# A change to a kernel

A Trainium2 kernel in Tile for eight cores. Each change is traced through the code before it is run; then its result is given, and at the end why.

## The inputs

From the reference program:

~~~python
kernel_name = 'mk_sandwich_d1_jaxref_r4_9164ea'
~~~

The reference program's inputs, by name, type and shape, before any split over the cores:

~~~text
L0_attn_x: bfloat16 [8, 512, 512]
L0_attn_w_qkv: bfloat16 [512, 1536]
L0_attn_w_o: bfloat16 [512, 512]
L0_ffn_ln1_w: bfloat16 [512]
L0_ffn_ln2_w: bfloat16 [512]
L0_ffn_kv_d_w: bfloat16 [512, 128]
L0_ffn_q_d_w: bfloat16 [512, 128]
L0_ffn_k_u_w: bfloat16 [128, 256]
L0_ffn_v_u_w: bfloat16 [128, 512]
L0_ffn_q_u_w: bfloat16 [128, 256]
L0_ffn_rope_k_w: bfloat16 [512, 256]
L0_ffn_rope_q_w: bfloat16 [128, 256]
L0_ffn_o_w: bfloat16 [512, 512]
L0_ffn_sh_gate: bfloat16 [512, 256]
L0_ffn_sh_up: bfloat16 [512, 256]
L0_ffn_sh_down: bfloat16 [256, 512]
L0_ffn_r_gate: bfloat16 [7, 512, 256]
L0_ffn_r_up: bfloat16 [7, 512, 256]
L0_ffn_r_down: bfloat16 [7, 256, 512]
L0_ffn_router_w: bfloat16 [512, 7]
L0_ffn_router_b: bfloat16 [7]
~~~

## The kernel

This version passes the check below. Parts that the changes do not touch are left out, as marked.

~~~python
import numpy as np
import ml_dtypes
import concourse.bass as bass
from concourse import mybir
from concourse.libnrt import PhysicalAddress, get_dma_mask_from_physical, logical_to_physical_core_id
AF = mybir.ActivationFunctionType
ALU = mybir.AluOpType
BF = mybir.dt.bfloat16
F32 = mybir.dt.float32
NB = 4
NH = 16
LAT_PE, LAT = 215.0, 130.0
SUM_LO, SUM_HI = 2.0 ** -80, 2.0 ** 80
LIMITS = {"g": 3, "s": 4, "gu": 2, "y": 2}
RESERVE = {"g": 1, "gu": 1, "y": 1}
BIAS = {"DVE": 300.0}
WINDOW = 40.0
STAGE = {
    "ln1": (344, 437, 345, 362),
    "qk": (196, -174, 124, 1310),
    "v": (258, 866, 157, -234),
    "a1": (-2127, 39, 1011, 37),
    "wo": (890, 595, 594, 860),
    "lat": (-62, 859, 452, 400),
    "a2": (-2197, 260, 83, -2198),
    "wo2": (845, 29, 341, 380),
    "rt": (-140, 195, 252, 250),
    "x1": (251, 1309, 261, 195),
    "side": (1727, 1327, 775, 438),
    "moe": (441, 889, 1212, 1503),
}
class Buf:
    def __init__(self, make, cls=None):
        self.make, self.cls, self.tile, self.slot = make, cls, None, None
        self.writers, self.readers, self.left = [], [], 0
    @property
    def t(self):
        if self.tile is None:
            self.tile = self.make()
        return self.tile
    def __getitem__(self, k):
        return self.t[k]
class Sched:
    def __init__(self, limits):
        self.ops, self.limits = [], limits
    def op(self, eng, dur, reads, writes, fn, prio=0.0):
        if not isinstance(eng, (list, tuple)):
            eng, dur, fn = [eng], [dur], [fn]
        i = len(self.ops)
        preds = set()
        for b in reads:
            preds.update(b.writers)
        for b in writes:
            preds.update(b.readers)
        for b in set(reads) | set(writes):
            b.left += 1
        for b in reads:
            b.readers.append(i)
        for b in writes:
            b.writers.append(i)
        preds.discard(i)
        self.ops.append((eng, dur, preds, list({*reads, *writes}), fn, prio))
        return i
    def run(self):
# ... lines 65 to 67 left out
        npred = [len(o[2]) for o in ops]
        for i, o in enumerate(ops):
            for p in o[2]:
                succ[p].append(i)
# ... lines 72 to 77 left out
        while avail:
            cands = []
            res = dict(RESERVE, s=4 if any(b.cls == "s" and b.slot is None for i in avail for b in ops[i][3]) else 0)
            for i in avail:
                eng, dur, preds, bufs, fn, prio = ops[i]
                est = ready_t[i]
                ok, need = True, {}
                for b in bufs:
                    if b.cls is not None and b.slot is None:
                        need[b.cls] = need.get(b.cls, 0) + 1
                for c, k in need.items():
                    sl = slots.get(c, [])
                    if c in used:
                        if c in ("gu", "y"):
                            held = sum(max(used[d], res[d]) for d in used if d != c)
                        else:
                            held = sum(used.values()) - used[c]
                        sl = banks if used[c] + k <= self.limits[c] and held + used[c] + k <= 8 else []
                    if len(sl) < k:
                        ok = False
# ... lines 98 to 112 left out
            for b in bufs:
                if b.cls is not None and b.slot is None:
                    sl = banks if b.cls in used else slots[b.cls]
                    sl.remove(min(sl))
                    b.slot = True
                    if b.cls in used:
                        used[b.cls] += 1
                b.left -= 1
                if b.left == 0 and b.cls is not None:
                    (banks if b.cls in used else slots[b.cls]).append(end + LAT)
                    if b.cls in used:
                        used[b.cls] -= 1
            for j in succ[i]:
                pe = ops[j][0][0] == "PE"
                lat = 2000.0 if eng == "SP" else 0.0 if (eng == "PE" and pe) else LAT_PE if eng == "PE" or pe else LAT
                ready_t[j] = max(ready_t[j], end + lat)
                npred[j] -= 1
# ... lines 130 to 136 left out
class Direct:
    def __init__(self):
        self.limits = {}
    def op(self, eng, dur, reads, writes, fn, prio=0.0):
        (fn[0] if isinstance(fn, list) else fn)()
def input_shard_spec():
    return {"L0_attn_x": (("core_a", "core_b", "hbm"), None, None)}
def _tables():
    bf = ml_dtypes.bfloat16
    ident = np.eye(128, dtype=np.float32)
    t = np.arange(512, dtype=np.float32)
    def tab(hd):
        inv = (1.0 / 10000.0 ** (np.arange(0, hd, 2, dtype=np.float32) / hd)).astype(np.float32)
        ang = np.outer(inv, t).astype(np.float32)
        return np.cos(ang), np.sin(ang)
    c, s = tab(32)
    cos1 = np.tile(np.concatenate([c, c], 0), (4, 1))
    sin1 = np.tile(np.concatenate([s, s], 0), (4, 1))
    c, s = tab(16)
    one, zero = np.ones((16, 512), np.float32), np.zeros((16, 512), np.float32)
    cos2 = np.tile(np.concatenate([one, c, c], 0), (4, 1))
    sin2 = np.tile(np.concatenate([zero, s, s], 0), (4, 1))
    p1 = np.zeros((128, 128), np.float32)
    p2 = np.zeros((128, 128), np.float32)
    for h in range(4):
        b = 32 * h
        for i in range(16):
            p1[b + 16 + i, b + i] = -1.0
            p1[b + i, b + 16 + i] = 1.0
        for i in range(8):
            p2[b + 24 + i, b + 16 + i] = -1.0
            p2[b + 16 + i, b + 24 + i] = 1.0
    e = np.zeros((4, 128, 128), np.float32)
    for j in range(8):
        odd, r, c0 = j // 4, 16 * j, 32 * (j % 4) + 16
        for i in range(16):
            e[odd, r + i, c0 + i] = 1.0
        for i in range(8):
            e[2 + odd, r + 8 + i, c0 + i] = -1.0
            e[2 + odd, r + i, c0 + 8 + i] = 1.0
    cosu, sinu = np.tile(np.concatenate([c, c], 0), (8, 1)), np.tile(np.concatenate([s, s], 0), (8, 1))
    small = np.concatenate([ident, p1, p2, *e], 1).astype(bf)
    big = np.concatenate([cos1, sin1, cos2, sin2, cosu, sinu], 1).astype(bf)
    return small, big
def kernel(tc, ins, outs):
    nc = tc.nc
    V, A, G, PE = nc.vector, nc.scalar, nc.gpsimd, nc.tensor
    x_in = ins["L0_attn_x"][0]
    EPS = 1e-5
    SC = float(1.0 / np.sqrt(32.0))
    small_np, big_np = _tables()
    small_d = nc.inline_tensor(small_np, name="c_small")
    big_d = nc.inline_tensor(big_np, name="c_big")
    out = outs[0]
    with (
        tc.sbuf_pool(name="w", bufs=1) as wp,
        tc.sbuf_pool(name="act", bufs=2) as ap,
        tc.sbuf_pool(name="pp", bufs=6) as ppool,
        tc.sbuf_pool(name="al", bufs=1) as al,
        tc.psum_pool(name="ps", bufs=1) as ps,
    ):
        S = Sched(dict(LIMITS))
        def keep(t):
            b = Buf(None)
            b.tile = t
            return b
        def load(dst, src, bytes_, buf, dst_tile=None):
            S.op("SP", max(385.0, bytes_ / 330.0), [], [buf], lambda: nc.sync.dma_start(out=dst, in_=src), -1000.0)
        x_t = [wp.tile([128, 512], BF, name=f"x{b}") for b in range(NB)]
        small = wp.tile([128, 896], BF, name="small")
        big = al.tile([128, 4, 512], BF, name="big", offset=16384)
        wqkv = [al.tile([128, 4, 512], BF, name=f"wqkv{i}", offset=4096 * i) for i in range(3)]
        wo1 = al.tile([128, 4, 512], BF, name="wo1", offset=20480)
        lnw = wp.tile([128, 2, 4], BF, name="lnw")
        wlat_r = al.tile([128, 4, 256], BF, name="wlat_r", offset=12288)
        wrk_r = al.tile([128, 4, 256], BF, name="wrk_r", offset=14336)
        wku_r = wp.tile([128, 3, 256], BF, name="wku_r")
        wvu = wp.tile([128, 512], BF, name="wvu")
        wo2 = al.tile([128, 4, 512], BF, name="wo2", offset=24576)
        wrt = wp.tile([128, 4, 7], BF, name="wrt")
        rbb = wp.tile([128, 7], BF, name="rbb")
        wgu = [wp.tile([128, 4, 512], BF, name=f"wgu{e}") for e in range(8)]
        wdn = [wp.tile([128, 2, 512], BF, name=f"wdn{e}") for e in range(8)]
        mhalf = wp.tile([128, 2], F32, name="mhalf")
        iota8 = wp.tile([128, 8], F32, name="iota8")
        lnwf = wp.tile([128, 2, 4], F32, name="lnwf")
        vaug = [[wp.tile([128, NH, 33], BF, name=f"vaug{a}_{b}") for b in range(NB)] for a in range(2)]
        wlat = wp.tile([128, 4, 256], BF, name="wlat")
        wrk = al.tile([128, 4, 256], BF, name="wrk", offset=28672)
        tabu = al.tile([128, 2, 512], BF, name="tabu", offset=30720)
        wku = wp.tile([128, NH, 32], BF, name="wku")
        wq2 = wp.tile([128, NH, 32], BF, name="wq2")
        ident, P1, P2 = small[:, 0:128], small[:, 128:256], small[:, 256:384]
        spread = lambda i: small[:, 384 + 128 * i:512 + 128 * i]
        X = [keep(t) for t in x_t]
        SMALL, SMALL2, TAB = keep(small), keep(small), [keep(big), keep(big), keep(tabu)]
        WQKV = [keep(t) for t in wqkv]
        WO1, WO2, WVU, WRT, RBB, LNW = keep(wo1), keep(wo2), keep(wvu), keep(wrt), keep(rbb), keep(lnw)
        WLATR, WRKR, WKUR = keep(wlat_r), keep(wrk_r), [keep(wku_r) for _ in range(3)]
        WLAT, WRK, WKU, WQ2 = keep(wlat), keep(wrk), keep(wku), keep(wq2)
        WGU, WDN = [keep(t) for t in wgu], [keep(t) for t in wdn]
        MHALF, IOTA, LNWF = keep(mhalf), keep(iota8), keep(lnwf)
        VA = [[keep(vaug[a][b]) for b in range(NB)] for a in range(2)]
        K1 = 1024
        wq_v = ins["L0_attn_w_qkv"].rearrange("(k p) c -> p k c", p=128)
        rows = lambda n: ins["L0_ffn_" + n].rearrange("(k p) c -> p k c", p=128)
        load(x_t[0][:], x_in[0:128, :], 128 * K1, X[0])
        load(small[:, 0:256], small_d[:, 0:256], 64 * K1, SMALL)
        load(wqkv[0][:], wq_v[:, :, 0:512], 512 * K1, WQKV[0])
        load(x_t[1][:], x_in[128:256, :], 128 * K1, X[1])
        load(big[:, 0:2, :], big_d[:, 0:1024].rearrange("p (a t) -> p a t", a=2), 256 * K1, TAB[0])
        load(wqkv[1][:], wq_v[:, :, 512:1024], 512 * K1, WQKV[1])
        load(x_t[2][:], x_in[256:384, :], 128 * K1, X[2])
        load(wqkv[2][:], wq_v[:, :, 1024:1536], 512 * K1, WQKV[2])
        load(x_t[3][:], x_in[384:512, :], 128 * K1, X[3])
        load(wo1[:], ins["L0_attn_w_o"].rearrange("(k p) c -> p k c", p=128), 512 * K1, WO1)
        load(lnw[:, 0, :], ins["L0_ffn_ln1_w"].rearrange("(k p) -> p k", p=128), 1, LNW)
        load(lnw[:, 1, :], ins["L0_ffn_ln2_w"].rearrange("(k p) -> p k", p=128), 1, LNW)
        load(wlat_r[:, :, 0:128], rows("kv_d_w"), 128 * K1, WLATR)
        load(wlat_r[:, :, 128:256], rows("q_d_w"), 128 * K1, WLATR)
        load(wrk_r[:], rows("rope_k_w"), 256 * K1, WRKR)
        load(small[:, 256:896], small_d[:, 256:896], 160 * K1, SMALL2)
        load(tabu[:], big_d[:, 2048:3072].rearrange("p (a t) -> p a t", a=2), 256 * K1, TAB[2])
        for i, n in enumerate(("k_u_w", "q_u_w", "rope_q_w")):
            load(wku_r[:, i, :], ins["L0_ffn_" + n][:, :], 64 * K1, WKUR[i])
        load(big[:, 2:4, :], big_d[:, 1024:2048].rearrange("p (a t) -> p a t", a=2), 256 * K1, TAB[1])
        load(wvu[:], ins["L0_ffn_v_u_w"][:, :], 128 * K1, WVU)
        load(wo2[:], rows("o_w"), 512 * K1, WO2)
        load(wrt[:], rows("router_w"), 8 * K1, WRT)
        load(rbb[:], ins["L0_ffn_router_b"][:].partition_broadcast(128), 1, RBB)
        for e in range(8):
            gs, us, ds_ = ((ins["L0_ffn_sh_" + n] if e == 0 else ins["L0_ffn_r_" + n][e - 1]) for n in ("gate", "up", "down"))
            load(wgu[e][:, :, 0:256], gs.rearrange("(k p) c -> p k c", p=128), 256 * K1, WGU[e])
            load(wgu[e][:, :, 256:512], us.rearrange("(k p) c -> p k c", p=128), 256 * K1, WGU[e])
            load(wdn[e][:], ds_.rearrange("(k p) c -> p k c", p=128), 256 * K1, WDN[e])
        both = ["DVE", "Pool"]
        def pool(dur, reads, writes, fn, prio):
            S.op("Pool", dur, reads, writes, fn, prio)
        pool(60, [], [MHALF], lambda: G.memset(mhalf[:], -0.5), -1)
        warm = wp.tile([128, 512], BF, name="warm")
        WARM = keep(warm)
        S.op("DVE", 200, [], [WARM], lambda: V.memset(warm[:], 0.0), -5)
        pwarm = Buf(lambda: ps.tile([128, 512], F32, name="pwarm", tag="bank", bufs=8), "g")
        for _ in range(8):
            S.op("PE", 427, [WARM], [pwarm], lambda: PE.matmul(pwarm[:], warm[:, 0:128], warm[:], start=True, stop=True), -5)
        for a in range(2):
            for b in range(NB):
                pool(80, [], [VA[a][b]], lambda t=vaug[a][b]: G.memset(t[:, :, 32:33], 1.0), 50 + 200 * a + 10 * b)
        pool(300, [], [WKU], lambda: G.memset(wku[:, :, 16:32], 0.0), 60)
        pool(200, [], [IOTA], lambda: G.iota(iota8[:], pattern=[[1, 8]], base=0, channel_multiplier=0,
                                             allow_small_or_imprecise_dtypes=True), 300)
        pool(100, [LNW], [LNWF], lambda: G.tensor_copy(lnwf[:], lnw[:]), 60)
        for k in range(4):
            S.op(both, [200, 894], [WLATR, LNWF], [WLAT], [lambda k=k, E=E: E.tensor_scalar(
                wlat[:, k, :], wlat_r[:, k, :], lnwf[:, 0, k:k + 1], None, op0=ALU.mult) for E in (V, G)], 70)
        for k in range(4):
            S.op(both, [200, 894], [WRKR, LNWF], [WRK], [lambda k=k, E=E: E.tensor_scalar(
                wrk[:, k, :], wrk_r[:, k, :], lnwf[:, 0, k:k + 1], None, op0=ALU.mult) for E in (V, G)], 80)
        for i, (dst, B, o0) in enumerate(((wku, WKU, 0), (wq2, WQ2, 0), (wq2, WQ2, 16))):
            S.op(both, [150, 336], [WKUR[i]], [B], [lambda i=i, dst=dst, o0=o0, E=E: E.tensor_copy(
                dst[:, :, o0:o0 + 16], wku_r[:, i, :].rearrange("p (h c) -> p h c", h=NH)) for E in (V, G)], 85)
        tri = wp.tile([128, 128], BF, name="tri")
        TRI = keep(tri)
        pool(60, [], [TRI], lambda: G.memset(tri[:], 1.0), 55)
        pool(240, [TRI], [TRI], lambda: G.affine_select(
            tri[:], tri[:], pattern=[[1, 128]], base=0, channel_multiplier=-1, compare_op=ALU.is_ge, fill=0.0), 55)
        GROUP = {"xT": ("T4", 6), "a1_oTs": ("T4", 6), "a2_oTs": ("T4", 6), "yT": ("T4", 6),
                 "xn": ("TK", 5), "hn": ("TK", 5), "o": ("TK", 5), "QT": ("QT", 5), "QT2": ("QT", 5)}
        def sb(name, shape, dt, bufs):
            pool = ppool if name.startswith("pt") else ap
            tag, bufs = GROUP.get(name, (name, bufs))
            S.limits.setdefault(tag, bufs)
            return Buf(lambda: pool.tile(list(shape), dt, name=name, tag=tag, bufs=bufs), tag)
        def pst(name, cls, shape=(128, 512), dt=F32):
            return Buf(lambda: ps.tile(list(shape), dt, name=name, tag="bank", bufs=8), cls)
        def per_block(name, shape, dt):
            return [keep(wp.tile(shape, dt, name=f"{name}{b}")) for b in range(NB)]
        KT = per_block("KT", [128, 4, 128], BF), per_block("KTb", [128, 4, 128], BF)
        U = per_block("U", [128, 512], F32)
        CSH = per_block("CSH", [128, 1], F32)
        H = per_block("H", [128, 512], F32)
        HT = per_block("HT", [128, 4, 128], BF)
        WT = per_block("WT", [128, 8], BF)
        OUT = [keep(wp.tile([128, 520 if b == 2 else 512], BF, name=f"OUT{b}")) for b in range(NB)]
        REC = wp.tile([128, 2, NB, NH], F32, name="REC")
        OUTP = [[keep(OUT[b].t) for _ in range(1 + (b == 3))] for b in range(NB)]
        RB, SAFE = [], False
        NPIECE = [1, 1, 1, 2]
        def rstd_of(src, sl, scale, bias, name, prio, on=("DVE", "Pool")):
            t = sb(name + "_t", [128, 1], F32, 4)
            r = sb(name + "_r", [128, 1], F32, 4)
            S.op(on, [75, 151], [src], [t], [lambda E=E: E.tensor_scalar(
                t[:], src[:, sl], scale, bias, op0=ALU.mult, op1=ALU.add) for E in (V, G)], prio)
            S.op("Pool", 510, [t, MHALF], [r], lambda: G.tensor_tensor(r[:], t[:], mhalf[:, 0:1], op=ALU.pow), prio)
            return r
        def stats(src, name, prio):
            st = sb(name + "_st", [128, 6], F32, 4)
            mv = sb(name + "_mv", [128, 2], F32, 4)
            S.op("DVE", 602, [src], [st], lambda: V.bn_stats(st[:], src[:]), prio)
            S.op("DVE", 75, [st], [mv], lambda: V.bn_aggr(mv[:], st[:]), prio)
            return mv
        def transpose4(src, name, prio, flat=lambda t: t[:]):
            pt = pst(name, "g", (128, 4, 128), BF)
            def f():
                for k in range(4):
                    PE.transpose(pt[:, k, :], flat(src)[:, 128 * k:128 * (k + 1)], ident)
            S.op("PE", 264, [src, SMALL], [pt], f, prio)
            return pt
        def copy4(src, name, prio, shape=(128, 4, 128), bufs=4):
            d = sb(name, shape, BF, bufs)
            n = int(np.prod(shape[1:]))
            S.op(["ACT", "DVE"], [50 + n * 0.834, 65 + n * 1.05], [src], [d], [lambda: A.copy(d[:], src[:]), lambda: V.tensor_copy(d[:], src[:])], prio)
            return d
        def rope(pq, a, b, dst, name, prio):
            qb = sb("qb", [128, 4, 128], BF, 4)
            S.op("ACT", 478, [pq], [qb], lambda: A.copy(qb[:], pq[:]), prio)
            pr = pst(name + "_rot", "g", (128, 4, 128))
            S.op("PE", 263, [qb, SMALL if a == 0 else SMALL2], [pr], lambda: PE.matmul(
                pr[:].rearrange("p a t -> p (a t)"), P1 if a == 0 else P2,
                qb[:].rearrange("p a t -> p (a t)"), start=True, stop=True), prio)
            cosb = big[:, 2 * a, 128 * b:128 * (b + 1)].unsqueeze(1).to_broadcast([128, 4, 128])
            sinb = big[:, 2 * a + 1, 128 * b:128 * (b + 1)].unsqueeze(1).to_broadcast([128, 4, 128])
            t1 = sb("t1", [128, 4, 128], BF, 3)
            t2 = sb("t2", [128, 4, 128], BF, 4)
            S.op(both, [335, 1107], [qb, TAB[a]], [t1], [lambda E=E: E.tensor_mul(t1[:], qb[:], cosb) for E in (V, G)], prio)
            S.op("DVE", 602, [pr, TAB[a]], [t2], lambda: V.tensor_mul(t2[:], pr[:], sinb), prio)
            S.op("DVE", 335, [t1, t2], [dst], lambda: V.tensor_add(dst[:], t1[:], t2[:]), prio)
        def attention(a, b, q, name, prio):
            nk = b + 1
            nh = {1: 4, 2: 2, 3: 1, 4: 1}[nk]
            ptiles = {}
            if nh == 4:
                groups = [[4 * t + r for t in range(4)] for r in range(4)]
            elif nh == 2:
                groups = [[4 * t + r for t in (2 * th, 2 * th + 1)] for th in range(2) for r in range(4)]
            else:
                groups = [[h] for h in range(NH)]
            o = sb("o", [128, NH, 32], BF, 4)
            def scores(quad):
                sps = [pst("s", "s", (128, nh, nk, 128)) for _ in quad]
                def f():
                    for i in range(nh):
                        for kb in range(nk):
                            for hs, sp in zip(quad, sps):
                                t, r = hs[i] // 4, hs[i] % 4
                                PE.matmul(sp[:, i, kb, :], KT[a][kb][32 * r:32 * r + 32, t, :],
                                          q[32 * r:32 * r + 32, t, :], start=True, stop=True)
                S.op("PE", 220 + nh * nk * 66, [q] + [KT[a][kb] for kb in range(nk)], sps, f, prio)
                for g0 in (0, 2):
                    pt = sb("pt", [128, 2 * nh, nk, 128], BF, 8)
                    def mask(lo, m, pt=pt):
                        d = lambda: pt[:, lo:lo + m, b, :]
                        S.op(both, [70 + m * 66, 124 + m * 114], [pt, TRI], [pt], [
                            lambda: V.tensor_mul(d(), d(), tri[:].unsqueeze(1).to_broadcast([128, m, 128])),
                            lambda: G.affine_select(d(), d(), pattern=[[0, m], [1, 128]], base=0,
                                                    channel_multiplier=-1, compare_op=ALU.is_ge, fill=0.0)], prio)
                    for j in range(2):
                        hs, sp = quad[g0 + j], sps[g0 + j]
                        S.op("ACT", 52 + nh * nk * 107, [sp], [pt], lambda pt=pt, sp=sp, j=j: A.activation(
                            pt[:, nh * j:nh * (j + 1), :, :], sp[:], AF.Exp, scale=SC), prio)
                        for i, h in enumerate(hs):
                            ptiles[h] = (pt, nh * j + i)
                        if nh > 1:
# ... lines 400 to 402 left out
            def safe_scores(hs, pt, i0):
                for i, h in enumerate(hs):
                    t, r = h // 4, h % 4
                    sp = pst("ss", "s", (128, nk, 128))
                    for kb in range(nk):
                        PE.matmul(sp[:, kb, :], q[32 * r:32 * r + 32, t, :], KT[a][kb][32 * r:32 * r + 32, t, :],
                                  start=True, stop=True)
                    sf, p = sb("f", [128, nk, 128], F32, 1), sb("sq", [128, nk, 128], BF, 1)
                    m = sb("ms", [128, 1], F32, 4)
                    A.copy(sf[:], sp[:])
                    G.affine_select(sf[:, b, :], sf[:, b, :], pattern=[[-1, 128]], base=0, channel_multiplier=1,
                                    compare_op=ALU.is_ge, fill=-3.0e38)
                    V.reduce_max(m[:], sf[:], axis=mybir.AxisListType.XY)
                    V.tensor_scalar(m[:], m[:], -SC, None, op0=ALU.mult)
                    A.activation(p[:], sf[:], AF.Exp, scale=SC, bias=m[:])
                    tp = pst("sT", "g", (128, nk, 128), BF)
                    for kb in range(nk):
                        PE.transpose(tp[:, kb, :], p[:, kb, :], ident)
                    V.tensor_copy(pt[:, i0 + i, :, :], tp[:])
                    ptiles[h] = (pt, i0 + i)
            def pv(po, h):
                pt, i = ptiles[h]
                def f():
                    for kb in range(nk):
                        PE.matmul(po[:, h % 8, :], pt[:, i, kb, :], VA[a][kb][:, h, :],
                                  start=(kb == 0), stop=(kb == nk - 1))
                S.op("PE", nk * 28, [pt] + [VA[a][kb] for kb in range(nk)], [po], f, prio)
            def norm(po, hf):
                rec = REC[:, a, b, 8 * hf:8 * hf + 8]
                rb = Buf(None)
                RB.append(rb)
                S.op("DVE", 115, [po], [rb], lambda: V.reciprocal(rec, po[:, :, 32]), prio)
                S.op("DVE", 335, [po, rb], [o], lambda: V.tensor_mul(
                    o[:, 8 * hf:8 * hf + 8, :], po[:, :, 0:32], rec.unsqueeze(2).to_broadcast([128, 8, 32])), prio)
            per_half = len(groups) // 2
            for hf in range(2):
                if nh == 4:
                    todo = groups if hf == 0 else []
                else:
                    todo = groups[hf * per_half:(hf + 1) * per_half]
                for i in range(0, len(todo), 4):
# ... lines 444 to 456 left out
        def proj512(lhs, w, W, name, prio):
            pp = pst(name, "g")
            def f(k0):
                for k in (k0, k0 + 1):
                    PE.matmul(pp[:], lhs[:, k, :], w[:, k, :], start=(k == 0), stop=(k == 3))
            S.op("PE", 526, [lhs, W], [pp], lambda: f(0), prio)
            S.op("PE", 526, [lhs, W, pp], [pp], lambda: f(2), prio)
            return pp
        def vcopy(pv, a, b, prio):
            S.op(["ACT", "DVE"], [478, 602], [pv], [VA[a][b]], [lambda f=f: f(
                VA[a][b][:, :, 0:32], pv[:].rearrange("p (h d) -> p h d", h=NH)) for f in (A.copy, V.tensor_copy)], prio)
        def pr(stage, b):
            return STAGE[stage][b]
        def chain(b):
# ... lines 471 to 474 left out
            S.op("DVE", 323, [X[b], mv, r], [xn], lambda: V.tensor_scalar(
                xn[:], X[b][:], mv[:, 0:1], r[:], op0=ALU.subtract, op1=ALU.mult), prio)
            xT = copy4(transpose4(xn, "xT_p", prio), "xT", prio)
            prio = pr("qk", b)
            def qk(pq, i, t):
                def f():
                    for k in range(4):
                        PE.matmul(pq[:, t, :], wqkv[i][:, k, 128 * t:128 * (t + 1)], xT[:, k, :],
                                  start=(k == 0), stop=(k == 3))
                S.op("PE", 264, [xT, WQKV[i]], [pq], f, prio)
            QT = sb("QT", [128, 4, 128], BF, 4)
# ... lines 486 to 498 left out
            S.op("DVE", 663, [pa, ra, X[b]], [U[b]], lambda: V.scalar_tensor_tensor(
                U[b][:], pa[:], ra[:], X[b][:], op0=ALU.mult, op1=ALU.add), prio)
# ... lines 501 to 508 left out
            S.op("DVE", 396, [U[b], mv2, r2], [y], lambda: V.tensor_scalar(
                y[:], U[b][:], mv2[:, 0:1], r2[:, 1:2], op0=ALU.subtract, op1=ALU.mult), prio)
# ... lines 511 to 518 left out
            def latf(j):
                for k in range(4):
                    PE.matmul(pl[:, j, :], wlat[:, k, 128 * j:128 * (j + 1)], yT[:, k, :],
                              start=(k == 0), stop=(k == 3))
# ... lines 523 to 526 left out
            def kr(u):
                for k in range(4):
                    PE.matmul(pu[:, u, :], wrk[:, k, 128 * u:128 * (u + 1)], yT[:, k, :], start=(k == 0), stop=(k == 3))
# ... lines 530 to 533 left out
                S.op("DVE", 335, [pu, TAB[2]], [tu[i]], lambda i=i: V.tensor_mul(
                    tu[i][:], pu[:], tabu[:, i, 128 * b:128 * (b + 1)].unsqueeze(1).to_broadcast([128, 2, 128])), prio)
            pk = pst("pk2", "g", (128, 4, 128))
            def kf():
                for t in range(4):
                    PE.matmul(pk[:, t, :], wku[:, 4 * t:4 * t + 4, :].rearrange("p h c -> p (h c)"), lat[:, 0, :],
                              start=True, stop=False)
                    for i in range(2):
                        PE.matmul(pk[:, t, :], spread(2 * i + t % 2), tu[i][:, t // 2, :], start=False, stop=(i == 1))
# ... lines 543 to 546 left out
            def qf():
                for t in range(4):
                    PE.matmul(pq2[:, t, :], wq2[:, 4 * t:4 * t + 4, :].rearrange("p h c -> p (h c)"), lat[:, 1, :],
                              start=True, stop=True)
# ... lines 551 to 560 left out
            S.op("DVE", 663, [y, irms, po], [H[b]], lambda: V.scalar_tensor_tensor(
                H[b][:], y[:], irms[:], po[:], op0=ALU.mult, op1=ALU.add), prio)
# ... lines 563 to 566 left out
            S.op("DVE", 396, [H[b], rr], [hn], lambda: V.tensor_scalar(hn[:], H[b][:], rr[:], None, op0=ALU.mult), prio)
            ht = transpose4(hn, "hT_p", prio)
            S.op("DVE", 602, [ht, LNWF], [HT[b]], lambda: V.tensor_mul(
                HT[b][:], ht[:], lnwf[:, 1, :].unsqueeze(2).to_broadcast([128, 4, 128])), prio)
            prio = pr("rt", b)
            prt = pst("prt", "g", (128, 7))
            def rf():
                for k in range(4):
                    PE.matmul(prt[:], HT[b][:, k, :], wrt[:, k, :], start=(k == 0), stop=(k == 3))
# ... lines 576 to 580 left out
            S.op("DVE", 76, [prt, RBB], [z], lambda: V.tensor_add(z[:], prt[:], rbb[:]), prio)
            S.op("ACT", 99, [z], [z], lambda: A.activation(z[:], z[:], AF.Exp, scale=-1.0), prio)
            S.op("DVE", 72, [z], [z], lambda: V.tensor_scalar(z[:], z[:], 1.0, None, op0=ALU.add), prio)
            S.op("Pool", 30, [], [s], lambda: G.memset(s[:, 7:8], -1.0), prio)
            S.op("DVE", 113, [z], [s], lambda: V.reciprocal(s[:, 0:7], z[:]), prio)
            S.op("DVE", 77, [s], [m8], lambda: V.max(m8[:], s[:]), prio)
            S.op("DVE", 77, [s, m8], [i8], lambda: V.max_index(i8[:], m8[:], s[:]), prio)
            S.op("DVE", 130, [m8], [den], lambda: V.tensor_scalar(den[:], m8[:, 0:1], m8[:, 1:2], 16.0, op0=ALU.add, op1=ALU.mult), prio)
            S.op("DVE", 75, [den], [den], lambda: V.reciprocal(den[:], den[:]), prio)
            S.op("DVE", 130, [m8, den], [wn], lambda: V.tensor_scalar(wn[:], m8[:, 0:2], den[:], None, op0=ALU.mult), prio)
            S.op("Pool", 125, [i8], [i8f], lambda: G.tensor_copy(i8f[:], i8[:, 0:2]), prio)
            for j in range(2):
                S.op("Pool", 363, [i8f, wn, IOTA], [w2], (lambda j=j: G.tensor_scalar(
                    w2[:, j, :], iota8[:], i8f[:, j:j + 1], wn[:, j:j + 1], op0=ALU.is_equal, op1=ALU.mult)), prio)
            S.op("Pool", 157, [w2], [WT[b]], lambda: G.tensor_add(WT[b][:], w2[:, 0, :], w2[:, 1, :]), prio)
        def moe(b):
            prio = pr("moe", b)
            WB = sb("WB", [128, 8, 128], BF, 2)
            S.op("Pool", 80, [], [WB], lambda: G.memset(WB[:, 0, :], 1.0 / 16.0), prio)
            def wbc(lo, n):
                pw = pst("pw", "g", (128, n, 128))
                def f():
                    for j in range(n):
                        PE.matmul(pw[:, j, :], WT[b][:, lo + j:lo + j + 1].to_broadcast([128, 128]), ident,
                                  start=True, stop=True)
                S.op("PE", 66 * n, [WT[b]], [pw], f, prio)
                S.op("ACT", 50 + 107 * n, [pw], [WB], lambda: A.copy(WB[:, 1 + lo:1 + lo + n, :], pw[:]), prio)
            py = pst("py", "y")
            fold = b == NB - 1
            if fold:
                Hb = sb("sq", [128, 512], BF, 1)
                S.op("ACT", 520, [H[b]], [Hb], lambda: A.copy(Hb[:], H[b][:]), prio)
                S.op("PE", 263, [Hb, SMALL], [py], lambda: PE.matmul(py[:], ident, Hb[:], start=True, stop=False), prio)
            def gate_up(e0, n):
                pg, pu = pst("pg", "gu", (128, n, 2, 128)), pst("pu", "gu", (128, n, 2, 128))
                def proj(dst, i, o0):
                    for j in range(2):
                        for k in range(4):
                            PE.matmul(dst[:, i, j, :], wgu[e0 + i][:, k, o0 + 128 * j:o0 + 128 * (j + 1)], HT[b][:, k, :],
                                      start=(k == 0), stop=(k == 3))
                th, sg = sb("th", [128, n, 2, 128], F32, 2), sb("sg", [128, n, 2, 128], BF, 4)
# ... lines 622 to 624 left out
                S.op("DVE", 60 + n * 300, [th, pg], [sg], lambda: V.scalar_tensor_tensor(
                    sg[:], th[:], 1.0, pg[:], op0=ALU.add, op1=ALU.mult), prio)
                S.op(both, [68 + n * 134, 140 + n * 484], [sg, WB], [sg], [lambda E=E: E.tensor_mul(
                    sg[:], sg[:], WB[:, e0:e0 + n, :].unsqueeze(2).to_broadcast([128, n, 2, 128])) for E in (V, G)], prio)
                for i in range(n):
                    S.op("PE", 528, [HT[b], WGU[e0 + i]], [pu], (lambda i=i: proj(pu, i, 256)), prio)
                S.op("DVE", 65 + n * 270, [sg, pu], [sg], lambda: V.tensor_mul(sg[:], sg[:], pu[:]), prio)
                return sg
            def down(hh, e0, n):
                def dn(i):
                    for j in range(2):
                        PE.matmul(py[:], hh[:, i, j, :], wdn[e0 + i][:, j, :], start=(e0 + i == 0 and j == 0 and not fold),
                                  stop=(e0 + i == 7 and j == 1))
                for i in range(n):
                    S.op("PE", 526, [hh, WDN[e0 + i]], [py], (lambda i=i: dn(i)), prio)
            def last_expert():
                pg, pus = pst("pg", "gu", (128, 2, 128)), [pst("pu", "gu", (128, 128)) for _ in range(2)]
                th, sg = sb("th", [128, 2, 128], F32, 2), [sb("sg", [128, 128], BF, 4) for _ in range(2)]
                def proj(dst, c):
                    for k in range(4):
                        PE.matmul(dst, wgu[7][:, k, c:c + 128], HT[b][:, k, :], start=(k == 0), stop=(k == 3))
                for j in range(2):
                    S.op("PE", 264, [HT[b], WGU[7]], [pg], lambda j=j: proj(pg[:, j, :], 128 * j), prio)
                S.op("ACT", 266, [pg], [th], lambda: A.activation(th[:], pg[:], AF.Tanh, scale=0.5), prio)
                for j in range(2):
                    S.op("DVE", 200, [th, pg], [sg[j]], lambda j=j: V.scalar_tensor_tensor(
                        sg[j][:], th[:, j, :], 1.0, pg[:, j, :], op0=ALU.add, op1=ALU.mult), prio)
                    S.op("DVE", 128, [sg[j], WB], [sg[j]], lambda j=j: V.tensor_mul(sg[j][:], sg[j][:], WB[:, 7, :]), prio)
                for j in range(2):
                    S.op("PE", 264, [HT[b], WGU[7]], [pus[j]], lambda j=j: proj(pus[j][:], 256 + 128 * j), prio)
                    S.op("DVE", 200, [sg[j], pus[j]], [sg[j]], lambda j=j: V.tensor_mul(sg[j][:], sg[j][:], pus[j][:]), prio)
                for j in range(2):
                    S.op("PE", 263, [sg[j], WDN[7]], [py], lambda j=j: PE.matmul(
                        py[:], sg[j][:], wdn[7][:, j, :], start=False, stop=(j == 1)), prio)
            for lo, n in ((0, 4), (4, 3)):
                wbc(lo, n)
            steps = [(0, 2), (2, 2), (4, 2), (6, 2)] if b < NB - 1 else [(0, 2), (2, 2), (4, 2), (6, 1), (7, 1)]
            for e0, n in steps:
                if e0 < 7:
                    down(gate_up(e0, n), e0, n)
                else:
                    last_expert()
            f, fm = sb("f", [128, 512], F32, 1), sb("fu", [128, 512], F32, 1)
            if fold:
                f = py
            else:
                S.op("DVE", 602, [py, H[b]], [f], lambda: V.tensor_add(f[:], py[:], H[b][:]), prio)
            mv = stats(f, "lnf", prio)
            r = rstd_of(mv, slice(1, 2), 1.0, EPS, "lnf", prio, ["DVE"] if b == NB - 1 else both)
            S.op("DVE", 602 if fold else 396, [f, mv], [fm], lambda: V.tensor_scalar(fm[:], f[:], mv[:, 0:1], None, op0=ALU.subtract), prio)
            n = NPIECE[b]
            for i in range(n):
                c = slice(512 // n * i, 512 // n * (i + 1))
                S.op("DVE", 60 + 600 // n, [fm, r, U[b]], [OUTP[b][i]], lambda c=c: V.scalar_tensor_tensor(
                    OUT[b][:, c], fm[:, c], r[:], U[b][:, c], op0=ALU.mult, op1=ALU.add), prio)
        def check():
            c = sb("fu", [128, 128], F32, 1)
            cnt, bad = sb("cnt", [128, 1], F32, 1), sb("badp", [128, 1], BF, 1)
            flat = REC[:].rearrange("p a b h -> p (a b h)")
            S.op("DVE", 200, RB, [c], lambda: V.tensor_scalar(c[:], flat, 1.0 / SUM_HI, None, op0=ALU.is_ge), 900)
            S.op("DVE", 250, [c], [c], lambda: V.scalar_tensor_tensor(
                c[:], flat, 1.0 / SUM_LO, c[:], op0=ALU.is_le, op1=ALU.mult), 900)
            S.op("DVE", 200, [c], [cnt], lambda: V.reduce_sum(cnt[:], c[:], axis=mybir.AxisListType.X), 900)
            S.op("DVE", 75, [cnt], [bad], lambda: V.tensor_scalar(bad[:], cnt[:], 127.5, None, op0=ALU.is_lt), 900)
            pb = pst("pbad", "g", (128, 1))
            S.op("PE", 66, [bad, ONES], [pb], lambda: PE.matmul(pb[:], ones[:], bad[:], start=True, stop=True), 900)
            S.op("DVE", 75, [pb], [OUTP[2][0]], lambda: V.tensor_copy(OUT[2][:, 512:520], pb[:].to_broadcast([128, 8])), 900)
        def gather(direct):
            width = [520 if b == 2 else 512 // NPIECE[b] for b in range(NB)]
            parts = [(b, i, p0, p1) for b in range(NB) for i in range(NPIECE[b])
                     for p0, p1 in (((0, 64), (64, 128)) if b == NB - 1 else ((0, 128),))]
            every, cc, ctx = [], [], []
            ENTER, LAND = Buf(None), {p: Buf(None) for p in parts}
            def enter():
                every.extend(al.tile([128, NPIECE[b], 8, width[b]], BF, name=f"every{b}", offset=(0, 8192, 24576, 16384)[b])
                             for b in range(NB))
                ctx.append(tc.collective(replica_groups=[list(range(8))], shared_outs=[t[:] for t in every], sems=len(parts)))
                cc.append(ctx[0].__enter__())
            def send(j, b, i, p0, p1):
                cc[0].remote_dma_broadcast_einops(every[b][p0:p1, i], OUT[b][p0:p1, width[b] * i:width[b] * (i + 1)],
                                                  remote_sem=cc[0].sems[j], repeat="R p f -> S p R f")
            def store(b, i, p0, p1):
                w = 512 // NPIECE[b]
                nc.sync.dma_start(out=out[:, 128 * b + p0:128 * b + p1, w * i:w * (i + 1)].rearrange("r p d -> p r d"),
                                  in_=every[b][p0:p1, i, :, 0:w])
            S.op("Pool", 2000, [], [ENTER, *WQKV, WO1, WO2, WLATR, WRKR, WRK, *TAB], enter, 990)
            def send_to_root():
                for arm in tc.SwitchCoreId([mybir.EngineType.Pool, mybir.EngineType.SP]):
                    rank = arm.logical % 8
                    phys = lambda r: logical_to_physical_core_id(arm.logical - rank + r, arm.node_id_4)
                    mask = lambda r: get_dma_mask_from_physical(phys(r), phys(0))
                    pa = PhysicalAddress.from_phys(phys(0), node_id=arm.node_id_4)
                    for j, (b, i, p0, p1) in enumerate(parts):
                        if b == NB - 1:
                            cc[0].remote_dma(every[b][p0:p1, i, rank, :], OUT[b][p0:p1, width[b] * i:width[b] * (i + 1)],
                                             remote_sem=cc[0].sems[j], pid=pa.pnc, routing_id=pa.rid, dma_engine_mask=mask(rank))
                    if rank == 0:
                        total = sum(bin(mask(r)).count("1") for r in range(8))
                        for j, (b, i, p0, p1) in enumerate(parts):
                            if b == NB - 1:
                                cc[0].wait_inc(cc[0].sems[j], total, acquire=[every[b][p0:p1, i]])
                                store(b, i, p0, p1)
            bcast = [p for p in parts if p[0] < NB - 1 or not direct]
            for j, part in enumerate(bcast):
                b, i, sent = part[0], part[1], Buf(None)
                S.op("Pool", 60, [ENTER, OUTP[b][i]], [sent], lambda j=j, part=part: send(j, *part), pr("moe", b))
                S.op("NET", 500 + 2950 // (NPIECE[b] * (2 if b == NB - 1 else 1)), [sent], [LAND[part]], lambda: None, 0)
            last = Buf(None)
            for j, part in enumerate(bcast):
                b, i, p0, p1 = part
                S.op("Pool", 45, [LAND[part], last], [LAND[part], last], lambda j=j, part=part: cc[0].wait_inc(
                    cc[0].sems[j], 16, acquire=[every[part[0]][part[2]:part[3], part[1]]]), 5000)
                S.op("SP", 400, [LAND[part]], [], lambda part=part: store(*part), 5000)
            if direct:
                S.op("Pool", 100, [last, *OUTP[NB - 1]], [last], send_to_root, 5500)
            S.op("Pool", 10, [last], [], lambda: ctx[0].__exit__(None, None, None), 6000)
            return lambda: every[2]
        ones = wp.tile([128, 128], BF, name="ones")
        ONES = keep(ones)
# ... lines 744 to 753 left out
        fsum, fint = wp.tile([128, 1], F32, name="fsum"), wp.tile([128, 1], mybir.dt.int32, name="fint")
# ... lines 755 to 757 left out
        with tc.If(unsafe > 0):
            S, SAFE = Direct(), True
            wqkv = [al.tile([128, 4, 512], BF, name=f"wqkv{i}", offset=4096 * i) for i in range(3)]
            wrk_r = al.tile([128, 4, 256], BF, name="wrk_r", offset=14336)
            big = al.tile([128, 4, 512], BF, name="big", offset=16384)
            wo1 = al.tile([128, 4, 512], BF, name="wo1", offset=20480)
            wo2 = al.tile([128, 4, 512], BF, name="wo2", offset=24576)
            wrk = al.tile([128, 4, 256], BF, name="wrk", offset=28672)
            tabu = al.tile([128, 2, 512], BF, name="tabu", offset=30720)
# ... lines 767 to 781 left out
~~~

## The check

Each version is built for the chip and then run in the instruction-level simulator with its race detector on. The run must end, and the outputs must be finite and agree with the reference within bounds. A version can fail by a data race, a semaphore race, a deadlock, NaN or inf, wrong values, a read of memory that it has not written, or a refusal by the build. The simulator fills memory that was never written with NaN and refuses most reads of bytes that still belong to an earlier tile. Tile gives a tile its slot at its first write; tiles of one tag take their slots in the order in which the code first writes them, while other ready work may be reordered; a deadlock over slots is found when the kernel is built.

## Change 1, to the kernel above

~~~diff
--- before.py
+++ after.py
@@ -15,6 +15,8 @@
 RESERVE = {"g": 1, "gu": 1, "y": 1}
 BIAS = {"DVE": 300.0}
 WINDOW = 40.0
+ROPE_DMA = (3, 1)
+SPREAD_DMA = 1
 STAGE = {
     "ln1": (344, 437, 345, 362),
     "qk": (196, -174, 124, 1310),
@@ -151,31 +153,27 @@
         return np.cos(ang), np.sin(ang)
     c, s = tab(32)
     cos1 = np.tile(np.concatenate([c, c], 0), (4, 1))
-    sin1 = np.tile(np.concatenate([s, s], 0), (4, 1))
+    sin1 = np.tile(np.concatenate([-s, s], 0), (4, 1))
     c, s = tab(16)
-    one, zero = np.ones((16, 512), np.float32), np.zeros((16, 512), np.float32)
-    cos2 = np.tile(np.concatenate([one, c, c], 0), (4, 1))
-    sin2 = np.tile(np.concatenate([zero, s, s], 0), (4, 1))
+    one, zero = np.ones((8, 512), np.float32), np.zeros((8, 512), np.float32)
+    cos2 = np.tile(np.concatenate([one, c, one, c], 0), (4, 1))
+    sin2 = np.tile(np.concatenate([zero, -s, zero, s], 0), (4, 1))
     p1 = np.zeros((128, 128), np.float32)
-    p2 = np.zeros((128, 128), np.float32)
     for h in range(4):
         b = 32 * h
         for i in range(16):
-            p1[b + 16 + i, b + i] = -1.0
+            p1[b + 16 + i, b + i] = 1.0
             p1[b + i, b + 16 + i] = 1.0
-        for i in range(8):
-            p2[b + 24 + i, b + 16 + i] = -1.0
-            p2[b + 16 + i, b + 24 + i] = 1.0
     e = np.zeros((4, 128, 128), np.float32)
     for j in range(8):
-        odd, r, c0 = j // 4, 16 * j, 32 * (j % 4) + 16
-        for i in range(16):
+        odd, r, c0 = j // 4, 16 * j, 32 * (j % 4) + 8
+        for i in range(8):
             e[odd, r + i, c0 + i] = 1.0
-        for i in range(8):
+            e[odd, r + 8 + i, c0 + 16 + i] = 1.0
             e[2 + odd, r + 8 + i, c0 + i] = -1.0
-            e[2 + odd, r + i, c0 + 8 + i] = 1.0
+            e[2 + odd, r + i, c0 + 16 + i] = 1.0
     cosu, sinu = np.tile(np.concatenate([c, c], 0), (8, 1)), np.tile(np.concatenate([s, s], 0), (8, 1))
-    small = np.concatenate([ident, p1, p2, *e], 1).astype(bf)
+    small = np.concatenate([ident, p1, *e], 1).astype(bf)
     big = np.concatenate([cos1, sin1, cos2, sin2, cosu, sinu], 1).astype(bf)
     return small, big
 def kernel(tc, ins, outs):
@@ -188,6 +186,7 @@
     small_d = nc.inline_tensor(small_np, name="c_small")
     big_d = nc.inline_tensor(big_np, name="c_big")
     out = outs[0]
+    wrow = [nc.dram_tensor(f"wrow{b}", [8, 128], BF) for b in range(NB)]
     with (
         tc.sbuf_pool(name="w", bufs=1) as wp,
         tc.sbuf_pool(name="act", bufs=2) as ap,
@@ -203,7 +202,7 @@
         def load(dst, src, bytes_, buf, dst_tile=None):
             S.op("SP", max(385.0, bytes_ / 330.0), [], [buf], lambda: nc.sync.dma_start(out=dst, in_=src), -1000.0)
         x_t = [wp.tile([128, 512], BF, name=f"x{b}") for b in range(NB)]
-        small = wp.tile([128, 896], BF, name="small")
+        small = wp.tile([128, 768], BF, name="small")
         big = al.tile([128, 4, 512], BF, name="big", offset=16384)
         wqkv = [al.tile([128, 4, 512], BF, name=f"wqkv{i}", offset=4096 * i) for i in range(3)]
         wo1 = al.tile([128, 4, 512], BF, name="wo1", offset=20480)
@@ -226,8 +225,8 @@
         tabu = al.tile([128, 2, 512], BF, name="tabu", offset=30720)
         wku = wp.tile([128, NH, 32], BF, name="wku")
         wq2 = wp.tile([128, NH, 32], BF, name="wq2")
-        ident, P1, P2 = small[:, 0:128], small[:, 128:256], small[:, 256:384]
-        spread = lambda i: small[:, 384 + 128 * i:512 + 128 * i]
+        ident, P1 = small[:, 0:128], small[:, 128:256]
+        spread = lambda i: small[:, 256 + 128 * i:384 + 128 * i]
         X = [keep(t) for t in x_t]
         SMALL, SMALL2, TAB = keep(small), keep(small), [keep(big), keep(big), keep(tabu)]
         WQKV = [keep(t) for t in wqkv]
@@ -255,7 +254,7 @@
         load(wlat_r[:, :, 0:128], rows("kv_d_w"), 128 * K1, WLATR)
         load(wlat_r[:, :, 128:256], rows("q_d_w"), 128 * K1, WLATR)
         load(wrk_r[:], rows("rope_k_w"), 256 * K1, WRKR)
-        load(small[:, 256:896], small_d[:, 256:896], 160 * K1, SMALL2)
+        load(small[:, 256:768], small_d[:, 256:768], 128 * K1, SMALL2)
         load(tabu[:], big_d[:, 2048:3072].rearrange("p (a t) -> p a t", a=2), 256 * K1, TAB[2])
         for i, n in enumerate(("k_u_w", "q_u_w", "rope_q_w")):
             load(wku_r[:, i, :], ins["L0_ffn_" + n][:, :], 64 * K1, WKUR[i])
@@ -282,7 +281,7 @@
         for a in range(2):
             for b in range(NB):
                 pool(80, [], [VA[a][b]], lambda t=vaug[a][b]: G.memset(t[:, :, 32:33], 1.0), 50 + 200 * a + 10 * b)
-        pool(300, [], [WKU], lambda: G.memset(wku[:, :, 16:32], 0.0), 60)
+        pool(300, [], [WKU], lambda: G.memset(wku[:].rearrange("p h (u v c) -> p h u v c", u=2, v=2)[:, :, :, 1, :], 0.0), 60)
         pool(200, [], [IOTA], lambda: G.iota(iota8[:], pattern=[[1, 8]], base=0, channel_multiplier=0,
                                              allow_small_or_imprecise_dtypes=True), 300)
         pool(100, [LNW], [LNWF], lambda: G.tensor_copy(lnwf[:], lnw[:]), 60)
@@ -292,9 +291,10 @@
         for k in range(4):
             S.op(both, [200, 894], [WRKR, LNWF], [WRK], [lambda k=k, E=E: E.tensor_scalar(
                 wrk[:, k, :], wrk_r[:, k, :], lnwf[:, 0, k:k + 1], None, op0=ALU.mult) for E in (V, G)], 80)
-        for i, (dst, B, o0) in enumerate(((wku, WKU, 0), (wq2, WQ2, 0), (wq2, WQ2, 16))):
+        for i, (dst, B, o0) in enumerate(((wku, WKU, 0), (wq2, WQ2, 0), (wq2, WQ2, 1))):
             S.op(both, [150, 336], [WKUR[i]], [B], [lambda i=i, dst=dst, o0=o0, E=E: E.tensor_copy(
-                dst[:, :, o0:o0 + 16], wku_r[:, i, :].rearrange("p (h c) -> p h c", h=NH)) for E in (V, G)], 85)
+                dst[:].rearrange("p h (u v c) -> p h u v c", u=2, v=2)[:, :, :, o0, :],
+                wku_r[:, i, :].rearrange("p (h u c) -> p h u c", h=NH, u=2)) for E in (V, G)], 85)
         tri = wp.tile([128, 128], BF, name="tri")
         TRI = keep(tri)
         pool(60, [], [TRI], lambda: G.memset(tri[:], 1.0), 55)
@@ -350,16 +350,24 @@
         def rope(pq, a, b, dst, name, prio):
             qb = sb("qb", [128, 4, 128], BF, 4)
             S.op("ACT", 478, [pq], [qb], lambda: A.copy(qb[:], pq[:]), prio)
-            pr = pst(name + "_rot", "g", (128, 4, 128))
-            S.op("PE", 263, [qb, SMALL if a == 0 else SMALL2], [pr], lambda: PE.matmul(
-                pr[:].rearrange("p a t -> p (a t)"), P1 if a == 0 else P2,
-                qb[:].rearrange("p a t -> p (a t)"), start=True, stop=True), prio)
+            by_dma = b >= ROPE_DMA[a]
+            if by_dma:
+                pr = sb("qb", [128, 4, 128], BF, 4)
+                def swap():
+                    for r in range(0, 128, 16):
+                        nc.sync.dma_start(out=pr[r:r + 16], in_=qb[r ^ 16:(r ^ 16) + 16])
+                S.op("SP", 500, [qb], [pr], swap, prio)
+            else:
+                pr = pst(name + "_rot", "g", (128, 4, 128))
+                S.op("PE", 263, [qb, SMALL], [pr], lambda: PE.matmul(
+                    pr[:].rearrange("p a t -> p (a t)"), P1,
+                    qb[:].rearrange("p a t -> p (a t)"), start=True, stop=True), prio)
             cosb = big[:, 2 * a, 128 * b:128 * (b + 1)].unsqueeze(1).to_broadcast([128, 4, 128])
             sinb = big[:, 2 * a + 1, 128 * b:128 * (b + 1)].unsqueeze(1).to_broadcast([128, 4, 128])
             t1 = sb("t1", [128, 4, 128], BF, 3)
             t2 = sb("t2", [128, 4, 128], BF, 4)
             S.op(both, [335, 1107], [qb, TAB[a]], [t1], [lambda E=E: E.tensor_mul(t1[:], qb[:], cosb) for E in (V, G)], prio)
-            S.op("DVE", 602, [pr, TAB[a]], [t2], lambda: V.tensor_mul(t2[:], pr[:], sinb), prio)
+            S.op("DVE", 335 if by_dma else 602, [pr, TAB[a]], [t2], lambda: V.tensor_mul(t2[:], pr[:], sinb), prio)
             S.op("DVE", 335, [t1, t2], [dst], lambda: V.tensor_add(dst[:], t1[:], t2[:]), prio)
         def attention(a, b, q, name, prio):
             nk = b + 1
@@ -656,8 +664,18 @@
                 for j in range(2):
                     S.op("PE", 263, [sg[j], WDN[7]], [py], lambda j=j: PE.matmul(
                         py[:], sg[j][:], wdn[7][:, j, :], start=False, stop=(j == 1)), prio)
-            for lo, n in ((0, 4), (4, 3)):
-                wbc(lo, n)
+            if b < SPREAD_DMA:
+                for lo, n in ((0, 4), (4, 3)):
+                    wbc(lo, n)
+            else:
+                pw, ws = pst("pw", "g", (8, 128)), sb("ws", [8, 128], BF, 2)
+                S.op("PE", 66, [WT[b], SMALL], [pw], lambda: PE.matmul(pw[:], WT[b][:], ident, start=True, stop=True), prio)
+                S.op("ACT", 160, [pw], [ws], lambda: A.copy(ws[:], pw[:]), prio)
+                row = Buf(None)
+                S.op("SP", 100, [ws], [row], lambda: nc.sync.dma_start(out=wrow[b][:, :], in_=ws[:]), prio)
+                S.op("SP", 800, [row], [WB], lambda: nc.sync.dma_start(
+                    out=WB[:, 1:8, :].rearrange("p e t -> p (e t)"),
+                    in_=wrow[b][0:7, :].rearrange("e t -> (e t)").partition_broadcast(128)), prio)
             steps = [(0, 2), (2, 2), (4, 2), (6, 2)] if b < NB - 1 else [(0, 2), (2, 2), (4, 2), (6, 1), (7, 1)]
             for e0, n in steps:
                 if e0 < 7:
~~~

### Trace

1. The diff in order.
 - Constants `ROPE_DMA = (3, 1)` and `SPREAD_DMA = 1` are added.
 - `_tables`: the signs move from `p1` into `sin1`. `cos2`/`sin2` become four strips of 8 rows, `p2` goes, and `e` gets new columns.
 - `small` has 768 columns instead of 896, with a new slice for `spread`.
 - DRAM tensors `wrow0..3` of [8,128] BF are created.
 - The `wku` memset and the three `wku`/`wq2` copies use a view (h,u,v,c).
 - `rope`: for `b >= ROPE_DMA[a]`, eight DMAs fill an SBUF tile of tag `qb` instead of a PSUM bank.
 - `moe`: for b = 1..3, `wbc` is replaced by one matmul to `pw` (8,128), a copy to `ws`, a store to `wrow[b]` and a broadcast load into `WB[:, 1:8, :]`.

2. Rotation for a=0. Before, output row b+i was −x[b+16+i], times s. Now `p1[b + 16 + i, b + i] = 1.0` gives +x[b+16+i], and `sin1` has −s in that half. Row b+16+i gets x[b+i] times s, as before. Both products agree with the old code.

3. Tables for a=1. `tab(16)` gives `c` with 8 rows, so `one, c, one, c` is 32 rows and `np.tile` by 4 makes 128. Head rows are now plain 0:8, rope first half 8:16, plain 8:16 at 16:24, rope second half 24:32. Exchanging 16-row halves sends row 24+i to row 8+i with −s and row 8+i to row 24+i with +s. Plain rows are multiplied by zero sine, so their exchange adds nothing. `P1` therefore serves b=0 as well.

4. Do q and k still agree in row order? `wku` takes `u=2, v=2`, hence c=8. Index o0=0 writes columns 0:8 and 16:24, and o0=1 writes 8:16 and 24:32. Source `(h u c)` is 16·2·8 = 256 columns. Query plain weights use 0 and query rope weights use 1. The key's v=1 columns are zeroed by the memset, disjoint from its copy, so all 32 columns of each head are written. The views have three free dimensions on both sides.

5. Spread for rope keys. Trip j=0: r=0, c0=8, so `e[0]` sends rows 0..7 to 8..15 and rows 8..15 to 24..31. `e[2]` sends rows 8..15 negated to 8..15 and rows 0..7 to 24..31. Trip j=5: odd=1, r=80, c0=40, inside head 1 of the tile. Trip j=7: r=112, c0=104, and the last column is 104+16+7 = 127. `sinu` keeps positive s, and the minus stays in `e`. The key matches the query layout of step 3.

6. Columns of `small`. ident 0:128, p1 128:256, four e blocks 256:768, so `spread(3)` is 640:768. The loads 0:256 and 256:768 cover everything. Rotation now needs only `SMALL`, written by the first load.

7. The exchange DMAs. r=0 reads 16:32, r=16 reads 0:16, r=64 reads 80:96, and r=112 reads 96:112. The eight writes cover 128 partitions without overlap. Source and destination are separate tiles, both BF, so there is no cast, which the Trainium skill ties to GpSimd. `t2` then reads two SBUF inputs starting in quadrant 0. The product with `pr` now takes bf16 input, but `pr` was already an exact permutation of bf16 `qb`.

8. Can tag `qb` with 4 slots lock? Each DMA rope holds a `qb` and asks for a second slot. A lock through the slots of `qb` alone needs four first tiles all waiting for a partner. The affected ropes are those with (a, b) = (0,3), (1,1), (1,2), (1,3). `Sched` counts both tiles through `cls`, and `b.left` frees `qb` once the exchange and `t1` are placed. The exchange is eligible as soon as its `ACT` copy is placed, while the next copy costs 478 on ACT. The early SP queue is busy with loads: about 11.3 MB at 330 bytes/ns is near 34 us, so an exchange could be placed late while other ropes copy. The selection and stall code is partly left out (run), and the stages of `chain` too. What is printed shows no certain lock, only a narrow margin. Once an order exists, it is the emission order and at most 4 tiles are open at each point.

9. The weight path. `pw` = `WT[b]`ᵀ times ident: lhsT [128,8], rhs [128,128], output [8,128] fp32, 512 bytes per partition, one bank. Row e holds the weights of column e. `ws` is written on all 8 partitions by ACT. The store fills 8×128, and the load takes rows 0:7 flat, 896 elements, into the 7·128 elements of `WB[:, 1:8, :]`. Old code put column lo+j in `WB[:, 1+lo+j]`, the same mapping. `WB[:, 0, :]` comes from the Pool memset. `gate_up` and `last_expert` list `WB` as read and follow both writers.

10. Is the load from `wrow[b]` ordered behind the store? Both go on SP. The Trainium skill's page on DMA says two DMAs through one queue are not ordered and need a wait on the first one's semaphore. `row` orders only the emission. The wait must come from Tile's dependency tracking of a DRAM tensor accessed under one name, which generates all semaphores and tracks RAW; the printed wording speaks of tiles. Nothing here bypasses that tracking: there is no critical section and no manual address. Each b has its own `wrow`, so no reuse arises between blocks. The safe branch rewrites them under the same tracking.

11. Could SP block on a store waiting for peers? Stores to `out` follow `wait_inc` on Pool, and all cores carry the same order. A later `WB` load waits behind them but no earlier send depends on it, since emission is topological. No cycle appears.

12. Space: `small` loses 256 bytes and `ws` adds 2×256, a net 256 bytes. PSUM use falls.

13. The algebra closes in every branch, and the operands are legal. The riskiest new access is `in_=wrow[b][0:7, :]` after `out=wrow[b][:, :]`, closed only by Tile's automatic RAW wait on that tensor. The `qb` slot margin is second. A pass is the forecast, with an unordered DRAM read the leading alternative.

Verdict before the run: it passes the check (chance of passing: 77 in 100).

### Result

The version passed the check.

## Why change 1 passed

A near version read memory that it had not written, or went out of bounds:

~~~text
concourse.bass_interp.WorkerFailure: Worker process crashed during simulation: 1 (exit code 1), 2 (exit code 1), 3 (exit code 1), 4 (exit code 1), 5 (exit code 1), 6 (exit code 1), 7 (exit code 1), 8 (exit code 1)
Worker 1 raised ValueError: qb_796: access pattern [[16384, 4], [1, 8192]] at element offset 8192, with 2-byte elements, spans bytes [0, 16384) of each partition, counted from the tensor's first byte there, but the tensor's bytes there are [0, 1024). On trn2 a run past the end does not wrap into the next partition: it lands on whatever is allocated after the tensor in the same one. Keep the access inside the tensor, or allocate one tensor that covers the whole range
[cut]
~~~

From that version to this one (the hunks that bear on the fault; 7 others are left out):

~~~diff
--- before.py
+++ after.py
@@ -357,14 +354,12 @@
             if by_dma:
                 pr = sb("qb", [128, 4, 128], BF, 4)
-                half = (16, 8)[a]
                 def swap():
-                    d, q = (t[:].rearrange("(g two i) a t -> two g i (a t)", two=2, i=half) for t in (pr, qb))
-                    for j in range(2):
-                        nc.sync.dma_start(out=d[j], in_=q[1 - j])
+                    for r in range(0, 128, 16):
+                        nc.sync.dma_start(out=pr[r:r + 16], in_=qb[r ^ 16:(r ^ 16) + 16])
                 S.op("SP", 500, [qb], [pr], swap, prio)
             else:
                 pr = pst(name + "_rot", "g", (128, 4, 128))
-                S.op("PE", 263, [qb, SMALL if a == 0 else SMALL2], [pr], lambda: PE.matmul(
-                    pr[:].rearrange("p a t -> p (a t)"), P1 if a == 0 else P2,
+                S.op("PE", 263, [qb, SMALL], [pr], lambda: PE.matmul(
+                    pr[:].rearrange("p a t -> p (a t)"), P1,
                     qb[:].rearrange("p a t -> p (a t)"), start=True, stop=True), prio)
             cosb = big[:, 2 * a, 128 * b:128 * (b + 1)].unsqueeze(1).to_broadcast([128, 4, 128])
~~~

The easiest place to break is the half exchange inside `rope`, the first SBUF-to-SBUF DMA there that moves rows between partitions. The passing line `nc.sync.dma_start(out=pr[r:r + 16], in_=qb[r ^ 16:(r ^ 16) + 16])` takes plain slices. Partitions come from dim 0 alone, 16 of them, and each row stays at 512 bf16 elements, 1024 bytes. Eight such DMAs cover 128 partitions.

The near version built the view `(g two i) a t -> two g i (a t)`. With `half` = 16, one row is 512 elements, so `g` steps 32·512 = 16384, count 4. `i` and `(a t)` merge into one run of 16·512 = 8192. Offset 8192 is `two` = 1. That is the message's `[[16384, 4], [1, 8192]]`: 16384 bytes in a partition whose tensor has 1024. The numbers fit a=0 (with `half` = 8, `g` would step 8192), hence b=3 if the near version had the same `ROPE_DMA`, and likely `q[1 - j]` at j=0; the message does not name the DMA.

The deciding rule is in the message and in the Trainium skill's SBUF and DMA pages: later dims step inside the partition and never reach another. The skill reports that on trn2 such a DMA runs and addresses wrong bytes. This kernel's own chip behaviour is not run.

The trace in hindsight. The forecast was right. Step 7 decided it: it recounted the eight slices and their coverage, but never tested the rule that partitions come from dim 0 only, which is where the near version fell. Step 11 is false in "Stores to `out` follow `wait_inc` on Pool": `cc[0].wait_inc` is called without `block_collective=True`, so it executes nothing and holds no engine; the stores wait for the count through `acquire=`. Step 8 leaned on the partly left-out `run` and `chain`; the build succeeding settles its slot doubt. Step 10's remark on the safe branch rested on left-out lines. The clean race-detector run settles its `wrow` doubt for the simulated path, where Tile's ordering held. Whether the safe branch executed is not shown.

To carry over. When a DMA is to permute partition blocks of an SBUF tile, multiply out the access pattern: only dim 0 may step partitions, and the later dims must stay within one row's bytes. A view that leaves several dims of an SBUF tile's partition axis in one DMA needs separate DMAs on plain partition slices, or the blocking on the DRAM side.
